# Semaphore ordering of the double-buffered hidden product in the vector engine's share of the FFN phase

A Trainium2 kernel in raw Bass, reviewed for correctness before it was run.

## The reference

~~~python
import numpy as np
import jax
import jax.numpy as jnp
def _softmax(x, axis=-1):
    return jax.nn.softmax(x, axis=axis)
def _gelu(x):
    return jax.nn.gelu(x, approximate=True)
def _silu(x):
    return jax.nn.silu(x)
def _sigmoid(x):
    return jax.nn.sigmoid(x)
def _layernorm(x, axis=-1, eps=1e-05):
    m = jnp.mean(x, axis=axis, keepdims=True)
    v = jnp.var(x, axis=axis, keepdims=True)
    return (x - m) / jnp.sqrt(v + eps)
def _scatter_add(tgt, idx, src, axis=0):
    return tgt.at[idx].add(src)
def _segment_sum(src, seg, n):
    return jax.ops.segment_sum(src, seg, n)
kernel_name = 'mk_seq_postln_d1_jaxref_r4_444ed0'
def setup_inputs(seed: int=0):
    np.random.seed(seed)
    _w = jnp.asarray
    def _L0_attn_setup():
        import jax, jax.numpy as jnp
        import numpy as np
        STAGES = 3
        CAUSAL = True
        def sine_positional_encoding(T, D, dtype=jnp.float32):
            pos = jnp.arange(T, dtype=dtype)[:, None]
            i = jnp.arange(D)[None, :]
            angle = pos / jnp.power(jnp.asarray(10000.0, dtype), (2 * (i // 2)).astype(dtype) / D)
            return jnp.where(i % 2 == 0, jnp.sin(angle), jnp.cos(angle))
        key = jax.random.key(seed)
        kX, kWp, kbp, kWf, kbf = jax.random.split(key, 5)
        B, T, D = (4, 1024, 256)
        X = jax.random.normal(kX, (B, T, D), dtype=jnp.float32)
        Wp = jax.random.normal(kWp, (D, (STAGES + 1) * D), dtype=jnp.float32) / np.sqrt(D)
        bp = jnp.zeros(((STAGES + 1) * D,), dtype=jnp.float32)
        Wf = jax.random.normal(kWf, (D, STAGES * D), dtype=jnp.float32) / np.sqrt(D)
        bf = jnp.zeros((STAGES * D,), dtype=jnp.float32)
        return {'X': X, 'Wp': Wp, 'bp': bp, 'Wf': Wf, 'bf': bf}
    _L0_attn_in = _L0_attn_setup()
    def _L0_ffn_setup():
        import jax, jax.numpy as jnp
        import numpy as np
        DIM = 256
        HIDDEN = 768
        SCALE = 1.0 / 127.0
        def _dequant(w_int, dtype):
            return w_int.astype(dtype) * jnp.asarray(SCALE, dtype)
        key = jax.random.key(seed)
        k_x, k_g, k_u, k_d = jax.random.split(key, 4)
        x = jax.random.normal(k_x, (4, 512, DIM), dtype=jnp.float32)
        w_gate = jax.random.randint(k_g, (HIDDEN, DIM), -127, 128, dtype=jnp.int32)
        w_up = jax.random.randint(k_u, (HIDDEN, DIM), -127, 128, dtype=jnp.int32)
        w_down = jax.random.randint(k_d, (DIM, HIDDEN), -127, 128, dtype=jnp.int32)
        return {'x': x, 'w_gate': w_gate, 'w_up': w_up, 'w_down': w_down}
    _L0_ffn_in = _L0_ffn_setup()
    _d = {'L0_attn_X': _L0_attn_in['X'], 'L0_attn_Wp': _L0_attn_in['Wp'], 'L0_attn_bp': _L0_attn_in['bp'], 'L0_attn_Wf': _L0_attn_in['Wf'], 'L0_attn_bf': _L0_attn_in['bf'], 'L0_ffn_w_gate': _L0_ffn_in['w_gate'], 'L0_ffn_w_up': _L0_ffn_in['w_up'], 'L0_ffn_w_down': _L0_ffn_in['w_down']}
    _x0 = _d['L0_attn_X']
    _d['L0_attn_X'] = jax.random.normal(jax.random.fold_in(jax.random.key(seed), 1), (4, 2048, 256), dtype=_x0.dtype)
    del _x0
    return _d
def reference(L0_attn_X, L0_attn_Wp, L0_attn_bp, L0_attn_Wf, L0_attn_bf, L0_ffn_w_gate, L0_ffn_w_up, L0_ffn_w_down):
    def _L0_attn_ref(X, Wp, bp, Wf, bf):
        import jax, jax.numpy as jnp
        import numpy as np
        STAGES = 3
        CAUSAL = True
        def sine_positional_encoding(T, D, dtype=jnp.float32):
            pos = jnp.arange(T, dtype=dtype)[:, None]
            i = jnp.arange(D)[None, :]
            angle = pos / jnp.power(jnp.asarray(10000.0, dtype), (2 * (i // 2)).astype(dtype) / D)
            return jnp.where(i % 2 == 0, jnp.sin(angle), jnp.cos(angle))
        B, T, D = X.shape
        xp = (jnp.einsum('btd,de->bte', X, Wp) + bp).reshape(B, T, STAGES + 1, D)
        pos = sine_positional_encoding(T, D, X.dtype)
        f = (pos @ Wf + bf).reshape(T, STAGES, D)
        if CAUSAL:
            xp = jnp.concatenate([xp, jnp.zeros_like(xp)], axis=1)
            f = jnp.concatenate([f, jnp.zeros_like(f)], axis=0)
        L = xp.shape[1]
        F = jnp.fft.rfft(f, axis=0)
        y = xp[:, :, 0, :]
        for i in range(STAGES):
            conv = jnp.fft.irfft(jnp.fft.rfft(y, axis=1) * F[None, :, i, :], n=L, axis=1)
            y = conv * xp[:, :, i + 1, :]
        return y[:, :T, :] if CAUSAL else y
    def _L0_ffn_ref(x, w_gate, w_up, w_down):
        import jax, jax.numpy as jnp
        import numpy as np
        DIM = 256
        HIDDEN = 768
        SCALE = 1.0 / 127.0
        def _dequant(w_int, dtype):
            return w_int.astype(dtype) * jnp.asarray(SCALE, dtype)
        wg = _dequant(w_gate, x.dtype)
        wu = _dequant(w_up, x.dtype)
        wd = _dequant(w_down, x.dtype)
        gate = jnp.einsum('bsd,hd->bsh', x, wg)
        up = jnp.einsum('bsd,hd->bsh', x, wu)
        h = jax.nn.silu(gate) * up
        return jnp.einsum('bsh,dh->bsd', h, wd)
    x = L0_attn_X
    x = _layernorm(x + _L0_attn_ref(x, L0_attn_Wp, L0_attn_bp, L0_attn_Wf, L0_attn_bf), axis=-1)
    x = _layernorm(x + _L0_ffn_ref(x, L0_ffn_w_gate, L0_ffn_w_up, L0_ffn_w_down), axis=-1)
    return x
_drawn_inputs = setup_inputs
def setup_inputs(seed=0):
    import zlib
    import numpy as np
    out = dict(_drawn_inputs(seed))
    spreads = {'L0_attn_bp': (0.0, 0.1), 'L0_attn_bf': (0.0, 0.1)}
    factors = {}
    for name, (base, spread) in spreads.items():
        noise = np.random.default_rng([zlib.crc32(name.encode()), seed]).standard_normal(out[name].shape)
        drawn = base * np.exp(spread * noise) if base else spread * noise
        out[name] = jnp.asarray(drawn.astype(out[name].dtype))
    for name, factor in factors.items():
        out[name] = (out[name] * factor).astype(out[name].dtype)
    return out
~~~

## The kernel before

This version failed with a data race:

~~~text
RaceCondition: Single-core race (core 0)
WRITE(hf) without proper synchronization with prior op READ(hf) which is DVE instruction #945, but this WRITE is only synchronized with DVE instructions through #938.
Prior Instruction I-3522 : DVE TensorTensor wait:S[hh_ready]>=2 out=[dt.float16@hl_set+512:[[6144, 128], [1, 512]]] in=[dt.float32@hf_set+512:[[1024, 128], [1, 512]], dt.float16@hh_set+512:[[6144, 128], [1, 512]]] op=AluOpType.subtract  update:S[hl_ready]++1
Current Instruction I-3526 : DVE TensorScalarPtr wait:S[hh_ready]>=2 out=[dt.float32@hf_set+512:[[1024, 128], [1, 512]]] in=[dt.float32@bu1_set:[[512, 128], [1, 512]], 0.000001922367125984252, dt.float32@sg_set+512:[[1024, 128], [1, 512]]] op0=AluOpType.mult reverse0=False op1=AluOpType.mult reverse1=False apply_transpose=False is_tensor_scalar_addr=False is_scalar_tensor_tensor=True is_tensor_tensor_scan=False negate_second_output=False  update:S[hf_ready]++1
~~~

~~~python
from contextlib import ExitStack
import numpy as np
import concourse.bass as bass
from concourse import mybir
F32 = mybir.dt.float32
F16 = mybir.dt.float16
I32 = mybir.dt.int32
ALU = mybir.AluOpType
ACT = mybir.ActivationFunctionType
AX_X = mybir.AxisListType.X
P = 128
NB, T, D = 4, 2048, 256
NS = 3
NA = T // P
NG, CG = 4, 64
NSUB, CS = 4, 16
W = NB * CG
SW = NB * CS
KT = D // P
NL = 2 * P
HID = 768
HM = HID // P
NTOK = NB * P
EPS = 1e-5
BSC = 2.0 ** -3
XS = 2.0 ** 10
HS = 2.0 ** -2
QS = 1.0 / 127.0
def program(nc, XT, X, WPG, BPG, WF, BFC, BFR, POSR, EF, EI, STEP, SEL, FLIP, ONES, IDENT, WGT, WUT, WDT, OUT):
    fscr = nc.dram_tensor("filter_rows", [NS * D, NL * 2], F16)
    y3scr = nc.dram_tensor("attn_out", [NG, P, NA * W], F32)
    fscr_ap, y3_ap = fscr.ap(), y3scr.ap()
    with ExitStack() as ctx:
        def sb(name, shape, dt=F32):
            return ctx.enter_context(nc.sbuf_tensor(name, shape, dt))
        def sem(name):
            return ctx.enter_context(nc.semaphore(name))
        def psum(name):
            return ctx.enter_context(nc.psum_tensor(name, [P, 512], F32))
        xp = sb("xp", [P, NA, NS + 1, W])
        yh = sb("yh", [P, NA, W], F16)
        yl = sb("yl", [P, NA, W], F16)
        toep = sb("toep", [P, NSUB, CS, 2 * P], F16)
        ef = sb("ef", [P, NA - 1, 4, P], F16)
        ei = sb("ei", [P, 2, T])
        step = sb("step", [P, NA - 1, P], F16)
        sel = sb("sel", [P, NA, P], F16)
        flip = sb("flip", [P, P], F16)
        wf = sb("wf", [P, 2, NS * D])
        wp = sb("wp", [P, KT, NG, (NS + 1) * CG])
        bp = sb("bp", [P, NG, (NS + 1) * CG])
        bfr = sb("bfr", [P, NS * D])
        bfc = sb("bfc", [P, NS * D // P])
        xt = sb("xt", [P, 2, KT, NB, P])
        prod = sb("prod", [P, 2, 2, 2 * W])
        gz = sb("gz", [P, 3, 2, W])
        pv = sb("pv", [P, W])
        pb = sb("pb", [P, W], F16)
        junk = sb("junk", [P, 4, W], F16)
        nrm = sb("nrm", [P, 4])
        nsum = sb("nsum", [P, 1])
        ebits = sb("ebits", [P, 1], I32)
        scl = sb("scl", [P, 1], I32)
        iscl = sb("iscl", [P, 1], I32)
        ones = sb("ones", [P, P])
        posr = xt[:, 0]
        frow = xp[:, 0:3].rearrange("p a s w -> p (a s w)").bitcast(F16)[:, 0:6 * 2 * NL].rearrange(
            "p (m l h) -> p m l h", m=6, h=2)
        ftmp = xp[:, 4, 0:3].rearrange("p s w -> p (s w)")
        bank = [psum(f"bank{i}") for i in range(8)]
        b_state, b_copy, b_pre = bank[4], bank[5:7], bank[7]
        dsum = xp[:, :, 0, :].bitcast(F16).rearrange("p a (u h w) -> p a u h w", u=NSUB, h=2)
        scale = scl[:, 0:1].bitcast(F32)
        unscale = iscl[:, 0:1].bitcast(F32)
        s_const = sem("s_const")
        s_wf = sem("s_wf")
        s_tab = sem("s_tab")
        f_done = sem("f_done")
        f_zero = sem("f_zero")
        f_tmp = sem("f_tmp")
        f_hi = sem("f_hi")
        f_rows = sem("f_rows")
        f_stored = sem("f_stored")
        xt_in = [sem(f"xt_in{k}") for k in range(2)]
        toep_in = [sem(f"toep_in{k}") for k in range(NSUB)]
        proj_done = sem("proj_done")
        proj_used = sem("proj_used")
        nrm_part = sem("nrm_part")
        nrm_ready = sem("nrm_ready")
        norm_done = sem("norm_done")
        ebits_ready = sem("ebits_ready")
        scale_ready = sem("scale_ready")
        yh_ready = sem("yh_ready")
        yl_ready = sem("yl_ready")
        toep_done = sem("toep_done")
        toep_high = sem("toep_high")
        toep_low = sem("toep_low")
        pre_done = sem("pre_done")
        pv_ready = sem("pv_ready")
        pb_hi = sem("pb_hi")
        pb_ready = sem("pb_ready")
        st_done = sem("st_done")
        st_copied = sem("st_copied")
        mult_done = sem("mult_done")
        gz_ready = sem("gz_ready")
        inv_done = sem("inv_done")
        gated = sem("gated")
        y3_out = sem("y3_out")
        block = ctx.enter_context(nc.Block())
        @block.sync
        def _(sp):
            sp.dma_start(wf[:], WF).then_inc(s_wf, 16)
            sp.dma_start(posr[:, 0, 0:2, :], POSR).then_inc(s_wf, 16)
            sp.dma_start(bfc[:], BFC).then_inc(s_wf, 16)
            sp.dma_start(wp[:], WPG).then_inc(s_const, 16)
            sp.dma_start(bp[:], BPG.partition_broadcast(P)).then_inc(s_const, 16)
            sp.dma_start(ones[:], ONES).then_inc(s_const, 16)
            sp.wait_ge(f_done, 6)
            sp.wait_ge(f_rows, 6)
            for m in range(6):
                sp.dma_start(fscr_ap[m * P:(m + 1) * P, :], frow[:, m].rearrange(
                    "p l h -> p (l h)")).then_inc(f_stored, 16)
            sp.dma_start(bfr[:], BFR.partition_broadcast(P)).then_inc(s_tab, 16)
            sp.dma_start(step[:], STEP).then_inc(s_tab, 16)
            sp.dma_start(sel[:], SEL).then_inc(s_tab, 16)
            sp.dma_start(flip[:], FLIP).then_inc(s_tab, 16)
            sp.dma_start(ef[:], EF).then_inc(s_tab, 16)
            sp.dma_start(ei[:], EI).then_inc(s_tab, 16)
            sp.wait_ge(f_stored, 6 * 16)
            with sp.Fori(0, NG) as g:
                for a in range(NA):
                    sp.wait_ge(proj_done, g * NA + max(a - 1, 0))
                    sp.dma_start(xt[:, a % 2], XT[:, :, a]).then_inc(xt_in[a % 2], 16)
                with sp.Fori(0, NS) as i:
                    n = g * NS + i
                    for u in range(NSUB):
                        sp.wait_ge(toep_done, n * NSUB)
                        src = bass.AP(tensor=fscr_ap.tensor, offset=(i * D + g * CG + u * CS) * (2 * NL),
                                      ap=[[2, P], [2 * NL, CS], [1, 2 * P]])
                        sp.dma_start(toep[:, u], src).then_inc(toep_in[u], 16)
                sp.wait_ge(gated, (g + 1) * NS * NA)
                sp.dma_start(y3_ap[bass.ds(g, 1)].rearrange("o p (a w) -> p (o a) w", w=W),
                             xp[:, :, 0]).then_inc(y3_out, 16)
            sp.wait_ge(y3_out, NG * 16)
        @block.tensor
        def _(pe):
            pe.wait_ge(s_wf, 48)
            for m in range(6):
                for h in range(2):
                    mm = pe.matmul(bank[m][:, 0:P], wf[:, h, m * P:(m + 1) * P],
                                   posr[:, 0, h, :], start=(h == 0), stop=(h == 1))
                mm.then_inc(f_done, 1)
            pe.wait_ge(s_const, 48)
            pe.wait_ge(f_tmp, 6)
            with pe.Fori(0, NG) as g:
                for a in range(NA):
                    pe.wait_ge(proj_used, g * NA + max(a - 1, 0))
                    if a == 0:
                        pe.wait_ge(gated, g * NS * NA)
                    pe.wait_ge(xt_in[a % 2], g * (NA // 2 * 16) + (a // 2 + 1) * 16)
                    for b in range(NB):
                        for k in range(KT):
                            mm = pe.matmul(bank[2 * (a % 2) + b // 2][:, (b % 2) * W:(b % 2 + 1) * W],
                                           xt[:, a % 2, k, b, :], wp[:, k, bass.ds(g, 1), :],
                                           start=(k == 0), stop=(k == KT - 1))
                    mm.then_inc(proj_done, 1)
                with pe.Fori(0, NS) as i:
                    n = g * NS + i
                    pe.wait_ge(nrm_ready, n + 1)
                    pe.matmul(b_pre[:, 0:1], ones[:], nsum[:], start=True, stop=True).then_inc(norm_done, 1)
                    for u in range(NSUB):
                        pe.wait_ge(toep_in[u], n * 16 + 16)
                        pe.wait_ge(yh_ready, n * NSUB + u + 1)
                        pe.wait_ge(yl_ready, n * NSUB + u + 1)
                        if u >= 2:
                            pe.wait_ge(toep_low, n * NSUB + u - 1)
                        for c in range(CS):
                            lag = toep[:, u, c, :].rearrange("p (t h) -> p h t", h=2)
                            cols = slice((u * CS + c) * NB, (u * CS + c + 1) * NB)
                            dst = bank[2 * (u % 2) + c // 8][:, (c % 8) * 64:(c % 8 + 1) * 64]
                            pe.matmul(dst, lag[:, 0], yh[:, :, cols], start=True, stop=False)
                            pe.matmul(dst, lag[:, 0], yl[:, :, cols], start=False, stop=False)
                            mm = pe.matmul(dst, lag[:, 1], yh[:, :, cols], start=False, stop=True)
                        mm.then_inc(toep_done, 1)
                    pe.wait_ge(s_tab, 96)
                    for a in range(NA - 1):
                        for y in (yh, yl):
                            mm = pe.matmul(b_pre[:, 0:W], step[:, a, :], y[:, a, :],
                                           start=(a == 0 and y is yh), stop=(a == NA - 2 and y is yl))
                    mm.then_inc(pre_done, 1)
                    for k in range(NA + 1):
                        if k < NA - 1:
                            pe.wait_ge(st_copied, n * (NA - 1) + k)
                            for q, (e, y) in enumerate(((0, yh), (0, yl), (2, yh))):
                                for h in range(2):
                                    mm = pe.matmul(b_state[:, h * W:(h + 1) * W], ef[:, k, e + h, :], y[:, k, :],
                                                   start=(k == 0 and q == 0 and h == 0),
                                                   stop=(k == NA - 2 and q == 2), skip_group_check=True)
                            mm.then_inc(st_done, 1)
                        if k >= 1:
                            a = k - 1
                            dst = bank[a % 2][:, 0:W]
                            if a <= 1:
                                pe.wait_ge(toep_low, n * NSUB + NSUB)
                            else:
                                pe.wait_ge(gated, n * NA + a - 1)
                            for h in range(2):
                                mm = pe.matmul(dst, flip[:], dsum[:, a, :, h, :],
                                               start=(h == 0), stop=(h == 1 and a == 0))
                            if a >= 1:
                                if a == 1:
                                    pe.wait_ge(pb_ready, n + 1)
                                pe.matmul(dst, sel[:, a, :], pb[:], start=False, stop=False)
                                pe.wait_ge(gz_ready, n * (NA - 1) + a)
                                for h in range(2):
                                    mm = pe.matmul(dst, ei[:, h, a * P:(a + 1) * P], gz[:, (a - 1) % 3, h, :],
                                                   start=False, stop=(h == 1))
                            mm.then_inc(inv_done, 1)
        @block.scalar
        def _(act):
            for m in range(6):
                act.wait_ge(f_tmp, m + 1)
                act.wait_ge(f_zero, 1)
                nc.scalar.activation(frow[:, m, 0:P, 0], ftmp[:, m * P:(m + 1) * P],
                                     ACT.Copy).then_inc(f_hi, 1)
            def square(seg, before):
                act.wait_ge(nrm_part, before)
                nc.scalar.activation(junk[:], xp[:, 4 * seg:4 * seg + 4, 0, :], ACT.Square,
                                     accum_out=nrm[:, seg:seg + 1]).then_inc(nrm_part, 1)
            with act.Fori(0, NG) as g:
                for seg in range(4):
                    act.wait_ge(proj_used, g * NA + 4 * seg + 4)
                    square(seg, g * (4 * (NS + 1)) + seg)
                with act.Fori(0, NS) as i:
                    n = g * NS + i
                    act.wait_ge(scale_ready, n + 1)
                    for u in range(NSUB):
                        nc.scalar.activation(yh[:, :, u * SW:(u + 1) * SW], xp[:, :, 0, u * SW:(u + 1) * SW],
                                             ACT.Copy, scale=scale).then_inc(yh_ready, 1)
                    for u in range(NSUB):
                        act.wait_ge(toep_done, n * NSUB + u + 1)
                        for h in range(2):
                            cols = slice(h * SW // 2, (h + 1) * SW // 2)
                            last = nc.scalar.activation(
                                dsum[:, :, u, 0, cols].rearrange("p a (c b) -> p c a b", b=NB),
                                bank[2 * (u % 2) + h][:, :].rearrange("p (c a b) -> p c a b", c=8, b=NB), ACT.Copy)
                        last.then_inc(toep_high, 1)
                    act.wait_ge(pv_ready, n + 1)
                    nc.scalar.activation(pb[:], pv[:], ACT.Copy).then_inc(pb_hi, 1)
                    for k in range(NA - 1):
                        act.wait_ge(st_done, n * (NA - 1) + k + 1)
                        act.wait_ge(mult_done, n * (NA - 1) + max(k - 1, 0))
                        nc.scalar.copy(b_copy[k % 2][:, :], b_state[:, :]).then_inc(st_copied, 1)
                        if k in (7, 11):
                            act.wait_ge(gated, n * NA + k - 3)
                            square((k - 7) // 4, g * (4 * (NS + 1)) + i * 4 + 4 + (k - 7) // 4)
                    for seg in (2, 3):
                        act.wait_ge(gated, n * NA + 4 * seg + 4)
                        square(seg, g * (4 * (NS + 1)) + i * 4 + 4 + seg)
        @block.vector
        def _(dve):
            nc.vector.memset(frow[:, :, P:NL, :], 0.0).then_inc(f_zero, 1)
            dve.wait_ge(s_wf, 48)
            for m in range(6):
                dve.wait_ge(f_done, m + 1)
                nc.vector.tensor_scalar(ftmp[:, m * P:(m + 1) * P], bank[m][:, 0:P],
                                        bfc[:, m:m + 1], None, ALU.add).then_inc(f_tmp, 1)
            for m in range(6):
                dve.wait_ge(f_hi, m + 1)
                nc.vector.tensor_tensor(frow[:, m, 0:P, 1], ftmp[:, m * P:(m + 1) * P],
                                        frow[:, m, 0:P, 0], ALU.subtract).then_inc(f_rows, 1)
            dve.wait_ge(f_stored, 6 * 16)
            dve.wait_ge(s_const, 48)
            with dve.Fori(0, NG) as g:
                dve.wait_ge(y3_out, g * 16)
                dve.wait_ge(nrm_part, g * (4 * (NS + 1)))
                for a in range(NA):
                    dve.wait_ge(proj_done, g * NA + a + 1)
                    for h in range(2):
                        last = nc.vector.tensor_tensor(
                            xp[:, a].rearrange("p s (c b) -> p (s c) b", b=NB)[:, :, 2 * h:2 * h + 2],
                            bank[2 * (a % 2) + h][:, :].rearrange("p (b c) -> p c b", b=2),
                            bp[:, bass.ds(g, 1), :].rearrange("p o c -> p (o c)").unsqueeze(2).broadcast_to(
                                [P, (NS + 1) * CG, 2]), ALU.add)
                    last.then_inc(proj_used, 1)
                with dve.Fori(0, NS) as i:
                    n = g * NS + i
                    dve.wait_ge(nrm_part, g * (4 * (NS + 1)) + i * 4 + 4)
                    nc.vector.tensor_reduce(nsum[:], nrm[:], AX_X, ALU.add).then_inc(nrm_ready, 1)
                    dve.wait_ge(norm_done, n + 1)
                    nc.vector.tensor_scalar(ebits[:], b_pre[:, 0:1].bitcast(I32), 24, None,
                                            ALU.logical_shift_right).then_inc(ebits_ready, 1)
                    dve.wait_ge(ebits_ready, n + 1)
                    nc.vector.tensor_scalar(scl[:], ebits[:], -float(1 << 23), float(199 << 23), ALU.mult, ALU.add)
                    nc.vector.tensor_scalar(iscl[:], ebits[:], float(1 << 23), float(55 << 23), ALU.mult,
                                            ALU.add).then_inc(scale_ready, 1)
                    dve.wait_ge(scale_ready, n + 1)
                    for u in range(NSUB):
                        dve.wait_ge(yh_ready, n * NSUB + u + 1)
                        nc.vector.scalar_tensor_tensor(
                            out=yl[:, :, u * SW:(u + 1) * SW], in0=xp[:, :, 0, u * SW:(u + 1) * SW], scalar=scale,
                            in1=yh[:, :, u * SW:(u + 1) * SW], op0=ALU.mult, op1=ALU.subtract).then_inc(yl_ready, 1)
                    def spread(t, rep):
                        v = t.unsqueeze(1).unsqueeze(3).broadcast_to([P, rep, CG, NB])
                        return v
                    for u in range(NSUB):
                        dve.wait_ge(toep_high, n * NSUB + u + 1)
                        for h in range(2):
                            cols = slice(h * SW // 2, (h + 1) * SW // 2)
                            last = nc.vector.tensor_tensor(
                                dsum[:, :, u, 1, cols].rearrange("p a (c b) -> p c a b", b=NB),
                                bank[2 * (u % 2) + h][:, :].rearrange("p (c a b) -> p c a b", c=8, b=NB),
                                dsum[:, :, u, 0, cols].rearrange("p a (c b) -> p c a b", b=NB), ALU.subtract)
                        last.then_inc(toep_low, 1)
                    dve.wait_ge(s_tab, 96)
                    dve.wait_ge(pre_done, n + 1)
                    nc.vector.scalar_tensor_tensor(
                        out=pv[:].rearrange("p (c b) -> p c b", b=NB),
                        in0=b_pre[:, 0:W].rearrange("p (c b) -> p c b", b=NB), scalar=BSC,
                        in1=bfr[:, bass.ds(i * D + g * CG, CG)].unsqueeze(2).broadcast_to([P, CG, NB]),
                        op0=ALU.mult, op1=ALU.mult).then_inc(pv_ready, 1)
                    for k in range(NA + 1):
                        if k < NA - 1:
                            dve.wait_ge(st_copied, n * (NA - 1) + k + 1)
                            dve.wait_ge(gz_ready, n * (NA - 1) + max(k - 1, 0))
                            for h in range(2):
                                last = nc.vector.tensor_tensor(
                                    prod[:, k % 2, h].rearrange("p (r c b) -> p r c b", r=2, b=NB),
                                    b_copy[k % 2][:, :].rearrange("p (r c b) -> p r c b", r=2, b=NB),
                                    spread(wf[:, h, bass.ds(i * D + g * CG, CG)], 2), ALU.mult)
                            last.then_inc(mult_done, 1)
                        if k == 0:
                            dve.wait_ge(pb_hi, n + 1)
                            nc.vector.tensor_tensor(pb[32:64, :], pv[32:64, :], pb[32:64, :],
                                                    ALU.subtract).then_inc(pb_ready, 1)
                        if k >= 1:
                            a = k - 1
                            dve.wait_ge(inv_done, n * NA + a + 1)
                            nc.vector.scalar_tensor_tensor(
                                out=xp[:, a, 0, :], in0=bank[a % 2][:, 0:W], scalar=unscale,
                                in1=xp[:, a, bass.ds(i + 1, 1), :].rearrange("p o w -> p (o w)"),
                                op0=ALU.mult, op1=ALU.mult).then_inc(gated, 1)
        @block.gpsimd
        def _(pool):
            with pool.Fori(0, NG) as g:
                with pool.Fori(0, NS) as i:
                    n = g * NS + i
                    for k in range(NA - 1):
                        pool.wait_ge(mult_done, n * (NA - 1) + k + 1)
                        pool.wait_ge(inv_done, n * NA + max(k - 1, 0))
                        pa, pbt = prod[:, k % 2, 0], prod[:, k % 2, 1]
                        nc.gpsimd.tensor_tensor(gz[:, k % 3, 0], pa[:, 0:W], pbt[:, W:2 * W], ALU.add)
                        nc.gpsimd.tensor_tensor(gz[:, k % 3, 1], pbt[:, 0:W], pa[:, W:2 * W],
                                                ALU.subtract).then_inc(gz_ready, 1)
    with ExitStack() as ctx:
        def sb(name, shape, dt=F32):
            return ctx.enter_context(nc.sbuf_tensor(name, shape, dt))
        def sem(name):
            return ctx.enter_context(nc.semaphore(name))
        def psum(name):
            return ctx.enter_context(nc.psum_tensor(name, [P, 512], F32))
        ident = sb("ident", [P, P])
        wi = sb("wi", [P, 3, 2 * HID], I32)
        wg = sb("wg", [P, KT, HID], F16)
        wu = sb("wu", [P, KT, HID], F16)
        wd = sb("wd", [P, HM, D], F16)
        ya = sb("ya", [P, 2, NG, W])
        xr = sb("xr", [P, 2, NB, D])
        x1 = sb("x1", [P, 2, NB, D])
        x1n = sb("x1n", [P, 3, NB, D])
        xh = sb("xh", [P, 2, KT, NTOK], F16)
        xl = sb("xl", [P, 2, KT, NTOK], F16)
        sg = sb("sg", [P, 2, NTOK])
        hf = sb("hf", [P, 2, NTOK])
        hh = sb("hh", [P, 2, HM, NTOK], F16)
        hl = sb("hl", [P, 2, HM, NTOK], F16)
        zz = sb("zz", [P, NB, D])
        oo = sb("oo", [P, 2, NB, D])
        st = sb("st", [P, 2, NB, 6])
        mv = sb("mv", [P, 2, NB, 2])
        rs = sb("rs", [P, 2, NB])
        mhalf = sb("mhalf", [P, NB])
        epst = sb("epst", [P, NB])
        tick = sb("tick", [P, 1])
        b_t = [psum(f"bt{k}") for k in range(KT)]
        b_g = [psum(f"bg{k}") for k in range(2)]
        b_u = [psum(f"bu{k}") for k in range(2)]
        b_d = [psum(f"bd{k}") for k in range(2)]
        w_in = sem("w_in")
        w_cast = sem("w_cast")
        ya_in = [sem(f"ya_in{k}") for k in range(2)]
        xr_in = [sem(f"xr_in{k}") for k in range(2)]
        x1_ready = sem("x1_ready")
        stats = sem("stats")
        mean1 = sem("mean1")
        vare = sem("vare")
        rstd = sem("rstd")
        const_ready = sem("const_ready")
        x1n_ready = sem("x1n_ready")
        tr_done = sem("tr_done")
        xh_ready = sem("xh_ready")
        xl_ready = sem("xl_ready")
        g_done = sem("g_done")
        u_done = sem("u_done")
        sg_ready = sem("sg_ready")
        hf_ready = sem("hf_ready")
        hh_ready = sem("hh_ready")
        hl_ready = sem("hl_ready")
        d_done = sem("d_done")
        zz_ready = sem("zz_ready")
        oo_ready = sem("oo_ready")
        out_done = [sem(f"out_done{k}") for k in range(2)]
        block = ctx.enter_context(nc.Block())
        xview = X.rearrange("b (a t) d -> t a b d", t=P)
        oview = OUT.rearrange("b (a t) d -> t a b d", t=P)
        yview = y3_ap.rearrange("g p (a w) -> p a g w", w=W)
        @block.sync
        def _(sp):
            def load(k, par):
                sp.dma_start(ya[:, par], yview[:, bass.ds(k, 1)].rearrange("p o g w -> p (o g) w")).then_inc(ya_in[par], 16)
                sp.dma_start(xr[:, par], xview[:, bass.ds(k, 1)].rearrange("p o b d -> p (o b) d")).then_inc(xr_in[par], 16)
            load(0, 0)
            load(1, 1)
            sp.dma_start(wi[:, 0].rearrange("p (k h) -> p k h", k=KT), WGT).then_inc(w_in, 16)
            sp.dma_start(wi[:, 1].rearrange("p (k h) -> p k h", k=KT), WUT).then_inc(w_in, 16)
            sp.dma_start(wi[:, 2].rearrange("p (k h) -> p k h", k=HM), WDT).then_inc(w_in, 16)
            sp.dma_start(ident[:], IDENT).then_inc(w_in, 16)
            def store(k, par):
                sp.wait_ge(oo_ready, k * NB + NB)
                sp.dma_start(oview[:, bass.ds(k, 1)].rearrange("p o b d -> p (o b) d"), oo[:, par]).then_inc(out_done[par], 16)
            with sp.Fori(0, NA // 2 - 1) as kk:
                for par in range(2):
                    k = kk * 2 + par
                    sp.wait_ge(x1_ready, k + 1)
                    load(k + 2, par)
                    store(k, par)
            store(NA - 2, 0)
            store(NA - 1, 1)
            sp.wait_ge(out_done[0], NA // 2 * 16)
            sp.wait_ge(out_done[1], NA // 2 * 16)
        @block.tensor
        def _(pe):
            def transposes(k, par):
                pe.wait_ge(x1n_ready, k * NB + NB)
                pe.wait_ge(xl_ready, k * KT)
                for t in range(KT):
                    for b in range(NB):
                        mm = pe.transpose(b_t[t][:, b * P:(b + 1) * P], x1n[:, par, b, t * P:(t + 1) * P], ident[:])
                    mm.then_inc(tr_done, 1)
            def gate_up(k, par):
                pe.wait_ge(xh_ready, k * KT + KT)
                pe.wait_ge(xl_ready, k * KT + KT)
                for m in range(HM):
                    for wt, bk, free, done in ((wg, b_g, sg_ready, g_done), (wu, b_u, hf_ready, u_done)):
                        pe.wait_ge(free, k * HM + m - 1 if m >= 2 else k * HM)
                        for t in range(KT):
                            for y in (xh, xl):
                                mm = pe.matmul(bk[m % 2][:, :], wt[:, t, m * P:(m + 1) * P], y[:, par, t, :],
                                               start=(t == 0 and y is xh), stop=(t == KT - 1 and y is xl))
                        mm.then_inc(done, 1)
            def down(k, par):
                pe.wait_ge(hh_ready, k * HM + HM)
                pe.wait_ge(hl_ready, k * HM + HM)
                pe.wait_ge(zz_ready, k * NB)
                for b in range(NB):
                    for m in range(HM):
                        for h in (hh, hl):
                            mm = pe.matmul(b_d[b // 2][:, (b % 2) * D:(b % 2 + 1) * D],
                                           h[:, par, m, b * P:(b + 1) * P], wd[:, m, :],
                                           start=(m == 0 and h is hh), stop=(m == HM - 1 and h is hl))
                    mm.then_inc(d_done, 1)
            pe.wait_ge(w_in, 64)
            pe.wait_ge(w_cast, 3)
            transposes(0, 0)
            gate_up(0, 0)
            transposes(1, 1)
            with pe.Fori(0, 2) as q:
                for r in range(6):
                    k = q * 6 + (r + 1)
                    gate_up(k, (r + 1) % 2)
                    transposes(k + 1, (r + 2) % 3)
                    down(k - 1, r % 2)
            for k in range(13, NA):
                gate_up(k, k % 2)
                if k + 1 < NA:
                    transposes(k + 1, (k + 1) % 3)
                down(k - 1, (k - 1) % 2)
            down(NA - 1, (NA - 1) % 2)
        @block.scalar
        def _(act):
            def split_x(k, par):
                act.wait_ge(tr_done, k * KT + KT)
                for t in range(KT):
                    nc.scalar.activation(xh[:, par, t, :], b_t[t][:, :], ACT.Copy, scale=XS).then_inc(xh_ready, 1)
            def hidden(k, par):
                for m in range(HM + 1):
                    if m < HM:
                        act.wait_ge(g_done, k * HM + m + 1)
                        act.wait_ge(hf_ready, k * HM + m - 1 if m >= 2 else k * HM)
                        nc.scalar.activation(sg[:, m % 2, :], b_g[m % 2][:, :], ACT.Silu,
                                             scale=QS / XS).then_inc(sg_ready, 1)
                    if m >= 1:
                        act.wait_ge(hf_ready, k * HM + m)
                        nc.scalar.activation(hh[:, par, m - 1, :], hf[:, (m - 1) % 2, :], ACT.Copy).then_inc(hh_ready, 1)
            split_x(0, 0)
            hidden(0, 0)
            split_x(1, 1)
            with act.Fori(0, NA // 2 - 1) as kk:
                for r in range(2):
                    k = kk * 2 + (r + 1)
                    hidden(k, (r + 1) % 2)
                    split_x(k + 1, r % 2)
            hidden(NA - 1, (NA - 1) % 2)
        @block.vector
        def _(dve):
            def norm_stats(src, slot, count):
                for b in range(NB):
                    last = nc.vector.bn_stats(st[:, slot, b, :], src[:, b, :])
                last.then_inc(stats, 1)
                dve.wait_ge(stats, count)
                nc.vector.memset(tick[:], 0.0)
                for b in range(NB):
                    last = nc.vector.bn_aggr(mv[:, slot, b, :], st[:, slot, b, :])
                last.then_inc(mean1, 1)
            def scaled(dst, src, slot, b):
                return nc.vector.tensor_scalar(dst[:, b, :], src[:, b, :], mv[:, slot, b, 0:1], rs[:, slot, b:b + 1],
                                               ALU.subtract, ALU.mult)
            def pre(k, par, n_stats):
                dve.wait_ge(ya_in[par], bass_half(k, par))
                dve.wait_ge(xr_in[par], bass_half(k, par))
                nc.vector.tensor_tensor(
                    x1[:, 0].rearrange("p b (g c) -> p b g c", g=NG),
                    ya[:, par].rearrange("p g (c b) -> p b g c", b=NB),
                    xr[:, par].rearrange("p b (g c) -> p b g c", g=NG), ALU.add).then_inc(x1_ready, 1)
                dve.wait_ge(x1_ready, k + 1)
                norm_stats(x1[:, 0], 0, n_stats)
            def bass_half(k, par):
                return (k - par) * 8 + 16
            def norm1(k, slot3, n_stats):
                dve.wait_ge(rstd, n_stats)
                for b in range(NB):
                    scaled(x1n[:, slot3], x1[:, 0], 0, b).then_inc(x1n_ready, 1)
            def split_x(k, par):
                for t in range(KT):
                    dve.wait_ge(xh_ready, k * KT + t + 1)
                    nc.vector.scalar_tensor_tensor(out=xl[:, par, t, :], in0=b_t[t][:, :], scalar=XS,
                                                   in1=xh[:, par, t, :], op0=ALU.mult,
                                                   op1=ALU.subtract).then_inc(xl_ready, 1)
            def product(k, m):
                dve.wait_ge(u_done, k * HM + m + 1)
                dve.wait_ge(sg_ready, k * HM + m + 1)
                dve.wait_ge(hh_ready, k * HM + m - 1 if m >= 2 else k * HM)
                nc.vector.scalar_tensor_tensor(out=hf[:, m % 2, :], in0=b_u[m % 2][:, :], scalar=HS * QS / XS,
                                               in1=sg[:, m % 2, :], op0=ALU.mult,
                                               op1=ALU.mult).then_inc(hf_ready, 1)
            def low(k, m, par):
                dve.wait_ge(hh_ready, k * HM + m + 1)
                nc.vector.tensor_tensor(hl[:, par, m, :], hf[:, m % 2, :], hh[:, par, m, :],
                                        ALU.subtract).then_inc(hl_ready, 1)
            def post_sum(k, slot3, n_stats):
                for b in range(NB):
                    dve.wait_ge(d_done, k * NB + b + 1)
                    nc.vector.scalar_tensor_tensor(
                        out=zz[:, b, :], in0=b_d[b // 2][:, (b % 2) * D:(b % 2 + 1) * D], scalar=QS / HS,
                        in1=x1n[:, slot3, b, :], op0=ALU.mult, op1=ALU.add).then_inc(zz_ready, 1)
                dve.wait_ge(zz_ready, k * NB + NB)
                norm_stats(zz, 1, n_stats)
            def post_norm(k, par, n_stats):
                dve.wait_ge(rstd, n_stats)
                for b in range(NB):
                    scaled(oo[:, par], zz, 1, b).then_inc(oo_ready, 1)
            def step_body(k, r2, r3, middle, has_prev, has_next, out_free):
                for m in range(HM):
                    product(k, m)
                    if m >= 1:
                        low(k, m - 1, r2)
                    if m == 1 and has_next:
                        pre(k + 1, 1 - r2, middle)
                    if m == 3 and has_next:
                        norm1(k + 1, (r3 + 1) % 3, middle)
                low(k, HM - 1, r2)
                if has_next:
                    split_x(k + 1, 1 - r2)
                if has_prev:
                    if out_free is not None:
                        dve.wait_ge(out_done[1 - r2], out_free)
                    post_sum(k - 1, (r3 + 2) % 3, middle + 1)
                    post_norm(k - 1, 1 - r2, middle + 1)
            nc.vector.memset(epst[:], EPS)
            nc.vector.memset(mhalf[:], -0.5).then_inc(const_ready, 1)
            pre(0, 0, 1)
            dve.wait_ge(w_in, 64)
            for wt, q in ((wg, 0), (wu, 1), (wd, 2)):
                nc.vector.tensor_copy(wt[:].rearrange("p k h -> p (k h)"), wi[:, q]).then_inc(w_cast, 1)
            norm1(0, 0, 1)
            split_x(0, 0)
            step_body(0, 0, 0, 2, False, True, None)
            with dve.Fori(0, 2) as q:
                for r in range(6):
                    k = q * 6 + (r + 1)
                    step_body(k, (r + 1) % 2, (r + 1) % 3, k * 2 + 1, True, True,
                              (q * 3 + r // 2) * 16)
            for k in range(13, NA):
                if k + 1 < NA:
                    step_body(k, k % 2, k % 3, 2 * k + 1, True, True, (k - 1) // 2 * 16)
                else:
                    step_body(k, k % 2, k % 3, 2 * k, True, False, (k - 1) // 2 * 16)
            k = NA
            dve.wait_ge(out_done[1], (k - 1) // 2 * 16)
            post_sum(k - 1, (k - 1) % 3, 2 * NA)
            post_norm(k - 1, 1, 2 * NA)
        @block.gpsimd
        def _(pool):
            pool.wait_ge(const_ready, 1)
            def root(slot, n):
                pool.wait_ge(mean1, n)
                nc.gpsimd.tensor_tensor(rs[:, slot], mv[:, slot, :, 1], epst[:], ALU.add).then_inc(vare, 1)
                pool.wait_ge(vare, n)
                nc.gpsimd.tensor_tensor(rs[:, slot], rs[:, slot], mhalf[:], ALU.pow).then_inc(rstd, 1)
            root(0, 1)
            root(0, 2)
            with pool.Fori(1, NA - 1) as k:
                root(0, k * 2 + 1)
                root(1, k * 2 + 2)
            root(1, 2 * NA - 1)
            root(1, 2 * NA)
def tables():
    k = np.arange(P)
    period = np.power(np.float32(10000.0), (2 * k).astype(np.float32) / np.float32(D)).astype(np.float32)
    t = np.arange(T)
    lag_angle = (t[:P, None].astype(np.float32) / period[None, :]).astype(np.float32).astype(np.float64)
    angle = t[:, None].astype(np.float64) / period[None, :].astype(np.float64)
    sin, cos = np.sin(angle), np.cos(angle)
    posr = np.stack([np.sin(lag_angle).T, np.cos(lag_angle).T], 1).astype(np.float32)
    high = [x.astype(np.float16) for x in (cos, sin)]
    low = [(x - h.astype(np.float64)).astype(np.float16) for x, h in zip((cos, sin), high)]
    ef = np.stack(high + low, 0).reshape(4, NA, P, P)[:, :NA - 1].transpose(2, 1, 0, 3)
    ei = np.stack([sin.T, cos.T], 1).astype(np.float32)
    row = np.arange(P)
    step = np.zeros((P, NA - 1, P), np.float16)
    sel = np.zeros((P, NA, P), np.float16)
    for a in range(NA):
        if a < NA - 1:
            step[:, a, (row < 64) & (row % 32 < NA) & (row % 32 > a)] = 1
        sel[[a, 32 + a], a, :] = 1 / BSC
    flip = (np.eye(P)[::-1]).astype(np.float16)
    return posr[:, :, ::-1], np.ascontiguousarray(ef), ei, step, sel, flip
def kernel(L0_attn_X, L0_attn_Wp, L0_attn_bp, L0_attn_Wf, L0_attn_bf, L0_ffn_w_gate, L0_ffn_w_up, L0_ffn_w_down):
    import concourse.bacc as bacc
    from concourse.bass_utils import run_bass_kernel_spmd
    X = np.asarray(L0_attn_X)
    posr, ef, ei, step, sel, flip = tables()
    def by_group(w):
        return w.reshape(w.shape[:-1] + (NS + 1, NG, CG)).swapaxes(-3, -2).reshape(w.shape[:-1] + (NG, (NS + 1) * CG))
    wf = np.asarray(L0_attn_Wf)
    bf = np.asarray(L0_attn_bf)
    arrays = {
        "XT": X.reshape(NB, NA, P, KT, P).transpose(4, 3, 1, 0, 2),
        "X": X,
        "WPG": by_group(np.asarray(L0_attn_Wp)).reshape(KT, P, NG, (NS + 1) * CG).transpose(1, 0, 2, 3),
        "BPG": by_group(np.asarray(L0_attn_bp)),
        "WF": np.stack([wf[0::2], wf[1::2]], 1),
        "BFC": bf.reshape(NS * D // P, P).T,
        "BFR": bf,
        "POSR": posr, "EF": ef, "EI": ei, "STEP": step, "SEL": sel, "FLIP": flip,
        "ONES": np.ones((P, P), np.float32), "IDENT": np.eye(P, dtype=np.float32),
        "WGT": np.asarray(L0_ffn_w_gate).T.reshape(KT, P, HID).transpose(1, 0, 2),
        "WUT": np.asarray(L0_ffn_w_up).T.reshape(KT, P, HID).transpose(1, 0, 2),
        "WDT": np.asarray(L0_ffn_w_down).T.reshape(HM, P, D).transpose(1, 0, 2),
    }
    nc = bacc.Bacc("TRN2", target_bir_lowering=False, num_devices=1)
    ins, args = {}, []
    for name, a in arrays.items():
        ins[f"in_{name}"] = np.ascontiguousarray(a)
        args.append(nc.dram_tensor(f"in_{name}", a.shape, mybir.dt.from_np(a.dtype), kind="ExternalInput").ap())
    args.append(nc.dram_tensor("out_x", [NB, T, D], F32, kind="ExternalOutput").ap())
    program(nc, *args)
    r = run_bass_kernel_spmd(nc, [ins], core_ids=[0])
    return r.results[0]["out_x"]
~~~

## The change

The FFN phase forms the gated hidden product in fp32 in `hf`, rounds it to fp16 in `hh` on ScalarE, and stores the remainder in `hl` on VectorE. `hf` has two slots, so a new product may overwrite a slot only after both readers of its old contents have finished. The change makes `product` wait for the `hl` subtraction of two steps earlier. That subtraction already waits for the fp16 rounding, so one wait covers both readers.

~~~diff
--- before.py
+++ after.py
@@ -548,9 +548,9 @@
                                                    op1=ALU.subtract).then_inc(xl_ready, 1)
             def product(k, m):
                 dve.wait_ge(u_done, k * HM + m + 1)
                 dve.wait_ge(sg_ready, k * HM + m + 1)
-                dve.wait_ge(hh_ready, k * HM + m - 1 if m >= 2 else k * HM)
+                dve.wait_ge(hl_ready, k * HM + m - 1 if m >= 2 else k * HM)
                 nc.vector.scalar_tensor_tensor(out=hf[:, m % 2, :], in0=b_u[m % 2][:, :], scalar=HS * QS / XS,
                                                in1=sg[:, m % 2, :], op0=ALU.mult,
                                                op1=ALU.mult).then_inc(hf_ready, 1)
             def low(k, m, par):
~~~

## The check

The check is the build for the chip, then a run in the instruction-level simulator with its race detector on. The run must end, and the outputs must be finite and agree with the reference within bounds. The ways it can end:

A. it passes
B. a data race: two accesses to the same memory (SBUF, PSUM or DRAM) that nothing orders, a PSUM bank conflict among them
C. a semaphore race: a wait that different increments can meet, or an increment or clear that is not ordered with a wait and can change what the wait sees
D. deadlock or hang: instructions wait on each other for ever, whether the build finds the cycle, the simulator stops, or the run times out
E. NaN or inf turns up in an output or on the way
F. wrong values: finite, but they differ from the reference by more than the check allows
G. a read of memory that was never written or still holds another tile's data, or an access out of bounds
H. the build refuses the kernel: no space, an operand or instruction that the hardware rules do not allow, or a check of the builder such as low-precision accumulation
I. the chip stops the program with an error

## The review, before the run

**The changed wait.** `low(k, m-2)` raises `hl_ready` to `k*HM + m-1`, which is exactly what `product(k, m)` waits for when m >= 2.
- For m < 2 the wait is `k*HM`, meaning every `low` of k-1. That covers `low(k-1, 4)` on slot 0 and `low(k-1, 5)` on slot 1.
- ScalarE's read of `hf` stays covered, because `low(k, m-2)` itself waited for `hh_ready >= k*HM + m-1`.
- VectorE issues `low(k, m-2)` before `product(k, m)`, so this wait cannot deadlock. The reported pair, `low(0,1)` then `product(0,3)`, is closed.

**What the old report shows.** Counting VectorE instructions gives 909 in the attention phase and 36 more up to `low(0,1)`, which is exactly #945. Instruction #938 is the last `bn_stats` of `pre(1)`. The attention phase therefore ran without a reported race. Program order on VectorE does not count as ordering, even for a read followed by a write. Everything later in the FFN phase is still unproven.

**Checked and found safe.**
- `sg`, `b_g`, `b_u`: the `sg_ready` and `hf_ready` waits lag by two, matching the two slots.
- `xh`, `xl`, `b_t`: `tr_done`, `xh_ready` and `xl_ready` chain; `transposes(k+1)` follows `gate_up(k-1)` on TensorE.
- `hh`, `hl`: `g_done` of k follows `down(k-2)`, which waited for `hl_ready`.
- `x1n`: three slots, indices agree modulo 3, and `post_sum(k-2)` finishes before `norm1(k+1)` writes.
- `x1`: `product(k,5)` waits for `low(k,3)`, which follows `norm1(k+1)`, so `pre(k+2)` is ordered.
- `st`, `mv`, `rs`: `stats`, `mean1` and `rstd` reach 32 on both sides; GpSimd's slots follow VectorE's order.
- `oo`: `(k-1)//2*16` equals the earlier stores of that parity; both `out_done` totals are 8 × 16.
- fp16 range: a normalized row of 256 is at most 16, and 16 × 1024 fits.

**`zz` in the tail: least trust.** `zz` has one buffer. `post_norm` reads it with `scaled(oo[:, par], zz, 1, b)`, and the next `post_sum` overwrites it. Inside the loop a whole `step_body` lies between them, and its `hl_ready` waits order the two.

After `step_body(15)` there is nothing between. `post_norm(14)` is followed by `dve.wait_ge(out_done[1], (k - 1) // 2 * 16)` and then `post_sum(15)`.
- The `out_done[1]` value is 112, met by the stores of k = 1, 3, …, 13. It depends on `post_norm(13)`, not `post_norm(14)`.
- `d_done >= 61` comes from `down(15)`, which waited only for `hh_ready`, `hl_ready` and `zz_ready >= 60`. The last of these marks `post_sum(14)`'s writes.
- VectorE's own last self-ordering is `rstd >= 31`, which reaches the `bn_aggr` before `post_norm(14)`.

The write of `zz[:, 0, :]` in `post_sum(15)` is thus unordered with the read of `zz[:, 0, :]` four VectorE instructions earlier. This is the same kind of fault as the reported one. `oo_ready` is raised by those reads, but VectorE never waits for it.

**`b_d` banks.** `down` puts b = 0,1 in one bank and b = 2,3 in the other, and raises `d_done` per b. `post_sum` reads b = 0 once `d_done` reaches `k*NB + 1`, while TensorE may still be writing b = 1 in the same bank and partitions. The Trainium skill's PSUM page says such a pair collides even on disjoint columns. If the detector works by bank, this fires as early as `post_sum(0)`.

Both suspects are missing order, and a race report would precede any comparison of values. No wait cycle was found.

A 0.06, B 0.87, C 0.01, D 0.01, E 0.01, F 0.02, G 0.01, H 0.005, I 0.005

Forecast: B

## The result

The version failed with a data race.

~~~text
PsumBankConflict: PSUM bank conflict (core 0): DVE READ(bd0) and the earlier PE WRITE(bd0) both use PSUM bank 6, partitions 0-31, and nothing orders them: the earlier instruction is PE instruction #5348 and engine DVE is only synchronized with PE instructions through #5336. Two engines may not access one 2048-byte PSUM bank within the same 32-partition quadrant at the same time, reads included and whether or not their bytes overlap (here partitions 0-127 on PE and 0-127 on DVE): the bank is one single-ported RAM per partition and the hardware does not arbitrate. On trn2 the NEFF runs to completion and NRT reports TRAINIUM_NC_ERROR_TYPE_PSUM_COLLISION (NRT_EXEC_COMPLETED_WITH_ERR, code 1004), a colliding read can return corrupted data and a colliding Activation or DVE write is mostly dropped; measured for every pairing of a PE write, an Activation read or write and a DVE read or write in one block, clean across quadrants and across banks. Order the two with a semaphore wait, or put them on different banks. (neuron-cc's scheduler fences such pairs, in a pass concourse does not run; Tile serializes the accesses to each PSUM bank.)
Prior Instruction I-2113 :  PE Matmult out=[dt.float32@bd0_set+256:[[512, 128], [1, 256]]] in=[dt.float16@wd_set+1280:[[1536, 128], [1, 256]], dt.float16@hl_set+2688:[[6144, 128], [1, 128]]] start_tensor_calc=False stop_tensor_calc=True tile_size=(128, 128) tile_position=(0, 0)  update:S[d_done]++1
Current Instruction I-3662 : DVE TensorScalarPtr wait:S[d_done]>=R[DVE_tmp_3659] out=[dt.float32@zz_set:[[1024, 128], [1, 256]]] in=[dt.float32@bd0_set:[[512, 128], [1, 256]], 0.031496062992125984, dt.float32@x1n_set:[[3072, 128], [1, 256]]] op0=AluOpType.mult reverse0=False op1=AluOpType.add reverse1=False apply_transpose=False is_tensor_scalar_addr=False is_scalar_tensor_tensor=True is_tensor_tensor_scan=False negate_second_output=False  update:S[zz_ready]++1
~~~

## The repair

A later version passed the same check. Against the failing version:

~~~diff
--- before.py
+++ after.py
@@ -461,14 +461,15 @@
             def down(k, par):
                 pe.wait_ge(hh_ready, k * HM + HM)
                 pe.wait_ge(hl_ready, k * HM + HM)
-                pe.wait_ge(zz_ready, k * NB)
+                pe.wait_ge(zz_ready, k * 2)
                 for b in range(NB):
                     for m in range(HM):
                         for h in (hh, hl):
                             mm = pe.matmul(b_d[b // 2][:, (b % 2) * D:(b % 2 + 1) * D],
                                            h[:, par, m, b * P:(b + 1) * P], wd[:, m, :],
                                            start=(m == 0 and h is hh), stop=(m == HM - 1 and h is hl))
-                    mm.then_inc(d_done, 1)
+                    if b % 2:
+                        mm.then_inc(d_done, 1)
             pe.wait_ge(w_in, 64)
             pe.wait_ge(w_cast, 3)
             transposes(0, 0)
@@ -558,12 +559,14 @@
                 nc.vector.tensor_tensor(hl[:, par, m, :], hf[:, m % 2, :], hh[:, par, m, :],
                                         ALU.subtract).then_inc(hl_ready, 1)
             def post_sum(k, slot3, n_stats):
-                for b in range(NB):
-                    dve.wait_ge(d_done, k * NB + b + 1)
+                dve.wait_ge(oo_ready, k * NB)
+                for h in range(2):
+                    dve.wait_ge(d_done, k * 2 + h + 1)
                     nc.vector.scalar_tensor_tensor(
-                        out=zz[:, b, :], in0=b_d[b // 2][:, (b % 2) * D:(b % 2 + 1) * D], scalar=QS / HS,
-                        in1=x1n[:, slot3, b, :], op0=ALU.mult, op1=ALU.add).then_inc(zz_ready, 1)
-                dve.wait_ge(zz_ready, k * NB + NB)
+                        out=zz[:, 2 * h:2 * h + 2, :], in0=b_d[h][:, :].rearrange("p (b c) -> p b c", b=2),
+                        scalar=QS / HS, in1=x1n[:, slot3, 2 * h:2 * h + 2, :], op0=ALU.mult,
+                        op1=ALU.add).then_inc(zz_ready, 1)
+                dve.wait_ge(zz_ready, k * 2 + 2)
                 norm_stats(zz, 1, n_stats)
             def post_norm(k, par, n_stats):
                 dve.wait_ge(rstd, n_stats)
~~~

## Which parts matter

Each of these was run through the same check:

- only the part of the repair at lines 464 to 464 (from `pe.wait_ge(zz_ready, k * NB)`) of the failing version: failed with a data race, as before
- only the part of the repair at lines 471 to 471 (from `mm.then_inc(d_done, 1)`) of the failing version: deadlocked ("DeadlockException: Deadlock detected! / simulate(): machine quiescent with 17 timeline(s) still parked — deadlock: /   core 0 I-2172: parked on DeviceAcquire { device: Engine { engine: PE, component: WAIT_STAGE }, role: OTHER, parts: DeviceParts { mask: 65535, mode: 0 } }")
- only the part of the repair at lines 561 to 566 (from `for b in range(NB):`) of the failing version: failed with a data race, as before
- the repair without its part at lines 464 to 464 (from `pe.wait_ge(zz_ready, k * NB)`) of the failing version: deadlocked ("DeadlockException: Deadlock detected! / simulate(): machine quiescent with 54 timeline(s) still parked — deadlock: /   core 0 I-2237: parked on DeviceAcquire { device: Engine { engine: PE, component: WAIT_STAGE }, role: OTHER, parts: DeviceParts { mask: 65535, mode: 0 } }")
- the repair without its part at lines 471 to 471 (from `mm.then_inc(d_done, 1)`) of the failing version: failed with a data race, as before
- the repair without its part at lines 561 to 566 (from `for b in range(NB):`) of the failing version: deadlocked ("DeadlockException: Deadlock detected! / simulate(): machine quiescent with 17 timeline(s) still parked — deadlock: /   core 0 I-2172: parked on DeviceAcquire { device: Engine { engine: PE, component: WAIT_STAGE }, role: OTHER, parts: DeviceParts { mask: 65535, mode: 0 } }")

## Why

**The fault.** `b_d` has two banks, and `down` puts two token blocks in each: `b_d[b // 2][:, (b % 2) * D:(b % 2 + 1) * D]`. TensorE raises `d_done` once per block, so half a bank counts as ready. In `post_sum`, `dve.wait_ge(d_done, k * NB + b + 1)` lets VectorE read block 0 after the first increment. TensorE goes straight on to block 1 in the other half of the same bank, on the same 128 partitions. Nothing orders that read and those writes. The columns are disjoint, but the rule is per bank and quadrant.

**The message, counted.**
- The PE write has offset 256 in `bd0`, `wd_set+1280` (m = 5) and `hl_set+2688` (slot 0, m = 5, b = 1). It is the last matmul of block 1.
- The DVE read has offset 0 in `bd0` and in `zz`, so it is block 0.
- TensorE matmuls in the attention phase: 12 + 4 × (128 + 3 × 390) = 5204.
- `transposes(0, 0)` adds 8, `gate_up(0, 0)` 48, `transposes(1, 1)` 8, `gate_up(1)` 48 and `transposes(2)` 8, giving 5324.
- `down(0)` ends block 0 at 5336 and block 1 at 5348. These are the message's two numbers, so the clash is `post_sum(0)` against `down(0)`.
- DVE holds `d_done >= 1`, which means #5336. The 12 matmuls of block 1 are unordered with its read.

The same code stood in the version before, whose run stopped at the earlier `hf` race. The `hl_ready` change did not cause this fault. This run was not stopped by the `hf` pair and got further.

**What the repair does.** `if b % 2:` raises `d_done` only when both blocks of a bank are done. `post_sum` waits for `k * 2 + h + 1` and reads the whole bank in one instruction. TensorE completes matmuls in order, so every write to the bank precedes the read. This cures the fault and does not merely silence the check. `pe.wait_ge(zz_ready, k * 2)` does not touch the clash; it matches the new count of two `zz_ready` increments per step.

**What the runs of parts show.**
- Line 464 alone, or lines 561–566 alone: race. `d_done` is still raised after block 0, and the first wait is still for 1.
- The repair without line 471: race, for the same reason.
- Line 471 alone, or the repair without 561–566: deadlock, with the same parked instruction reported. By the code, `post_sum(0)` needs `d_done >= 3` at b = 2, but `down(0)` now raises only 2. The third increment belongs to `down(1)`, which follows `gate_up(2)` on TensorE. `gate_up(2)` stops at m = 2 on `hf_ready >= 13`. That value comes from `product(2, 0)`, which follows `post_sum(0)` on VectorE. So VectorE waits for `down(1)`, and TensorE waits for `product(2, 0)`.
- The repair without line 464: deadlock. `down(1)` waits at its head for `zz_ready >= 4`, and `post_sum(0)` raised 2. The third increment is in `post_sum(1)`, which first waits for `d_done >= 3`, raised later inside `down(1)`.

All three parts are therefore needed together. For the bank clash alone, a smaller form that keeps the old counts would be `dve.wait_ge(d_done, k * NB + b // 2 * 2 + 2)` (not run).

**Not settled.** `dve.wait_ge(oo_ready, k * NB)` has nothing to do with this message. It orders the overwrite of `zz` after the reads in the previous `post_norm`. It lies inside the part at 561–566, so no run isolates it. Whether the `zz` tail would have been reported without it is not shown.

## On a chip

Yes, whenever the read of block 0 overlaps TensorE's writes of block 1: the Trainium skill's PSUM page says such accesses raise `PSUM_COLLISION` (status 1004), even on disjoint columns, and that colliding reads mostly return wrong data. By the code, TensorE issues block 1 directly after raising `d_done`, so overlap is possible. No chip run is shown, so how often it would happen is open.

## The review in hindsight

The letter was right. The deciding step was asking, for each access, which semaphore value stands behind it, and noting that `down` "puts b = 0,1 in one bank and b = 2,3 in the other, and raises `d_done` per b". The paragraph on `b_d` named the actual fault and the step at which it fired, `post_sum(0)`.

The ranking was the flaw. The review called the `zz` tail the place of least trust and put the bank clash second, behind "If the detector works by bank". The question named a PSUM bank conflict among the data races, and the PSUM page gives the rule by bank and quadrant, so that condition could have been dropped. Order in time also favoured `b_d`: `post_sum(0)` runs in the first `step_body` that has a predecessor, while the `zz` tail is reached only after the last one.

The `zz` suspicion was neither confirmed nor refuted. The run stopped long before it, and the repair adds an `oo_ready` wait there that no run isolates.

## What to carry to other kernels

When two accumulation groups share a PSUM bank and quadrant and TensorE goes straight on from one to the other, check that the consumer's wait can be met only after the last group in that bank. If TensorE goes straight on without waiting for the consumer, a wait that an earlier group's signal meets lets another engine read while TensorE still writes the bank, and disjoint columns do not help. When the rate of a semaphore changes, recount every wait on it and on the semaphores its consumers raise: here each partial edit that was run either kept the race or deadlocked. After a race is fixed, check the later code afresh, because the earlier report stopped the run before reaching it.
